# A change to a kernel

A Trainium2 kernel in Tile. Each change is traced through the code before it is run; then its result is given, and at the end why.

## The inputs

From the reference program:

~~~python
kernel_name = 'mk_gnn_ffn_d2_gnn_r8_5fb8da'
~~~

The reference program's inputs, by name, type and shape:

~~~text
x: float32 [6250, 256]
src: int32 [100000]
dst: int32 [100000]
L0_gnn_weight: float32 [256, 256]
L0_gnn_attn_l: float32 [4, 64]
L0_gnn_attn_r: float32 [4, 64]
L0_ffn_router_w1: float32 [256, 128]
L0_ffn_router_b1: float32 [128]
L0_ffn_router_w2: float32 [128, 6]
L0_ffn_router_b2: float32 [6]
L0_ffn_expert_w1: float32 [6, 256, 256]
L0_ffn_expert_b1: float32 [6, 256]
L0_ffn_expert_w2: float32 [6, 256, 256]
L0_ffn_expert_b2: float32 [6, 256]
L0_ffn_expert_w3: float32 [6, 256, 256]
L0_ffn_expert_b3: float32 [6, 256]
L1_gnn_W: float32 [256, 256]
L1_gnn_att_src: float32 [4, 64]
L1_gnn_att_dst: float32 [4, 64]
L1_gnn_bias: float32 [256]
L1_ffn_Wg: float32 [256, 8]
L1_ffn_bg: float32 [8]
L1_ffn_W1: float32 [8, 256, 1024]
L1_ffn_b1: float32 [8, 1024]
L1_ffn_W2: float32 [8, 1024, 256]
L1_ffn_b2: float32 [8, 256]
~~~

## The kernel

This version passes the check below. Parts that the changes do not touch are left out, as marked.

~~~python
from contextlib import ExitStack
from functools import partial
import concourse.bass as bass
import concourse.tile as tile
from concourse import mybir
from concourse._compat import with_exitstack
from concourse.masks import make_identity
F32 = mybir.dt.float32
BF16 = mybir.dt.bfloat16
I32 = mybir.dt.int32
AF = mybir.ActivationFunctionType
OP = mybir.AluOpType
AX = mybir.AxisListType
ET = mybir.EngineType
PSUM = bass.MemoryType.PSUM
DRAM = bass.MemoryType.DRAM
P = 128
# ... lines 18 to 26 left out
def gnn_moe_kernel(ctx: ExitStack, tc: tile.TileContext, a: dict, out: bass.AP):
    nc = tc.nc
    x, src, dst = a["x"], a["src"], a["dst"]
    N, D = x.shape
    NE = src.shape[0]
    H, C = a["L0_gnn_attn_l"].shape
# ... lines 33 to 37 left out
    SB = EB // 3
    assert D == H * C == 2 * P and NCK * P >= NR + 2 * EB and NT <= P
    keep = ctx.enter_context(tc.tile_pool(name="keep", bufs=1))
    whole = tc.tile_pool(name="whole", bufs=1)
# ... lines 42 to 52 left out
    eps = keep.tile([P, 1], F32, name="eps")
    nc.vector.memset(eps, LN_EPS)
# ... lines 55 to 83 left out
    before = keep.tile([P, P], F32, name="before")
    nc.vector.tensor_scalar(before, iota_f, pos, None, op0=OP.is_gt)
    def order(ep, ps, wp):
        def small():
# ... lines 88 to 96 left out
        ph = small()
# ... lines 98 to 107 left out
        run = ep.tile([P, NT + 1], F32, name="run")
        nc.vector.memset(run[:, 0:1], 0.0)
        nc.vector.tensor_tensor_scan(run[:, 1:], hist, zero, 0.0, OP.add, OP.add)
        pc = small()
# ... lines 112 to 120 left out
        for g in range(0, NT, 7):
            wv = wp.tile([P, 7, P], F32, name=f"win{g}")
            wins.append((g, wv))
            for t in range(7):
                nc.gpsimd.indirect_dma_start(
                    out=wv[:, t, :], out_offset=None, in_=up_d[:, :],
                    in_offset=bass.IndirectOffsetOnAxis(ap=row_i[:, g + t : g + t + 1], axis=0),
# ... lines 128 to 141 left out
        pn = small()
# ... lines 143 to 170 left out
        pt_ = small()
# ... lines 172 to 177 left out
        for g in range(0, NT, 7):
            pr_ = small()
# ... lines 180 to 183 left out
            pl = ep.tile(sv, F32, name="place", bufs=2)
            nc.vector.tensor_add(pl, pw, tot[:, 1:2, :].to_broadcast(sv))
            nc.vector.tensor_mul(pl, pl, hot[:, g : g + 7, :])
            nc.vector.tensor_reduce(rank[:, g : g + 7], pl, AX.X, OP.add)
        rank_i = ep.tile([P, NT], I32, name="rank_i")
        nc.vector.tensor_copy(rank_i, rank)
        def put(t):
            i = nc.gpsimd.indirect_dma_start(
                out=meta_d[:, :], out_offset=bass.IndirectOffsetOnAxis(ap=rank_i[:, t : t + 1], axis=0),
                in_=meta[:, t, :], in_offset=None,
            )
            tc.declare_no_dep(i.ins, group="metaputs", reason="each row is written once")
            tc.add_to_no_dep_group("metaputs", i.ins)
        yield [partial(put, t) for t in range(NT)]
    def sources(ep):
# ... lines 199 to 206 left out
        def take(t):
            nc.gpsimd.indirect_dma_start(
                out=idx[:, OFFS[t] : OFFS[t + 1]], out_offset=None, in_=flat,
                in_offset=bass.IndirectOffsetOnAxis(ap=start_i[:, t : t + 1], axis=0),
            )
        return [partial(take, t) for t in range(NT)]
    def room(ep, ps, bad):
# ... lines 214 to 216 left out
        while t < NT:
            u = t
            while u < NT and CAPS[u] == CAPS[t]:
# ... lines 220 to 232 left out
    def edges(ep, eps_p):
        rows = {}
        for name, v, pad in (("src", src, 0), ("dst", dst, -1)):
# ... lines 236 to 255 left out
            rows[name] = f
        nc.scalar.dma_start(dst_d.rearrange("(c p) e -> p c e", p=P), rows["dst"])
        for c in range(NCK):
            pt = eps_p.tile([P, 2, P], F32, name="pt", bufs=1)
            nc.tensor.transpose(pt[:, 0, :], rows["src"][:, c, :], ident)
            nc.tensor.transpose(pt[:, 1, :], rows["dst"][:, c, :], ident)
# ... lines 262 to 265 left out
        nc.vector.tensor_scalar(lifted, rows["dst"], 0.0, BIG, op0=OP.is_lt, op1=OP.mult)
        nc.vector.tensor_add(lifted, lifted, rows["dst"])
        nc.scalar.dma_start(up_d.rearrange("(c p) e -> p c e", p=P), lifted)
        nc.vector.tensor_copy(heads, rows["dst"][:, :, 0])
        return rows["dst"], lifted
# ... lines 271 to 316 left out
    def ln_moments(pool, xs, n):
        st = pool.tile([P, n, 6], F32, name="ln_st")
        mv = pool.tile([P, n, 2], F32, name="ln_mv")
        for i in range(n):
            nc.vector.bn_stats(st[:, i, :], xs[:, i, :])
            nc.vector.bn_aggr(mv[:, i, :], st[:, i, :])
        return mv, pool.tile([P, n], F32, name="ln_rs")
    def ln_finish(mv, rs):
        nc.scalar.activation(rs, mv[:, :, 1], AF.Sqrt, bias=eps)
        nc.vector.reciprocal(rs, rs)
    def ln_stats(pool, xs, n):
        mv, rs = ln_moments(pool, xs, n)
        ln_finish(mv, rs)
        return mv, rs
# ... lines 331 to 361 left out
    def gnn0():
# ... lines 363 to 365 left out
        with tc.tile_pool(name="g0", bufs=2) as pool, tc.tile_pool(name="g0w", bufs=1) as wp, \
                tc.tile_pool(name="g0p", bufs=2, space=PSUM) as psum:
            we = gat_weight(wp, a["L0_gnn_weight"], (a["L0_gnn_attn_r"], a["L0_gnn_attn_l"]))
            for g, n in groups:
                mv, rs = ln_stats(pool, x_all[:, g : g + n, :], n)
                hb = pool.tile([P, n, D + 2 * H], F32, name="hb")
                for i in range(n):
                    xT = pool.tile([P, 2, P], F32, name="xT", bufs=3)
                    ln_transposed(pool, psum, g + i, mv[:, i, 0:1], rs[:, i : i + 1], xT)
# ... lines 375 to 380 left out
    def takes0(pool, t0_d, a0_d, g, n):
        gt = pool.tile([P, n, D + H], F32, name="gt", bufs=3)
        al = pool.tile([P, n, H], F32, name="al", bufs=3)
        def take(out_t, tab, ids):
            nc.gpsimd.indirect_dma_start(out=out_t, out_offset=None, in_=tab[:, :],
                                         in_offset=bass.IndirectOffsetOnAxis(ap=ids, axis=0))
        steps = []
        for i in range(n):
            steps.append(partial(take, gt[:, i, :], t0_d, dst_i[:, g + i : g + i + 1]))
            steps.append(partial(take, al[:, i, :], a0_d, src_i[:, g + i : g + i + 1]))
# ... lines 391 to 400 left out
    def mixed0(pool, q):
        g, n, s, m = q["g"], q["n"], q["s"], q["m"]
        nc.vector.tensor_reduce(m, s, AX.X, OP.add)
        nc.vector.reciprocal(m, m)
# ... lines 405 to 420 left out
    NB = 256
    NTB = NB // P
    REG = NT * P + NB
    RW = D + 8
    C_WD, C_W1, C_E0, C_TOK, C_S, C_R = D, D + 1, D + 2, D + 3, D + 4, D + 5
    class Routed:
        def __init__(self, name, n_e, b_cols, keep_pool, ids, own=False):
# ... lines 428 to 433 stand in the diff
            kp = keep_pool
            rank = kp.tile([P, n_e], F32, name="rank")
            nc.gpsimd.iota(rank, pattern=[[-1, n_e]], base=n_e, channel_multiplier=0,
                           allow_small_or_imprecise_dtypes=True)
            reg = kp.tile([P, n_e], F32, name="reg")
            nc.gpsimd.iota(reg, pattern=[[REG, n_e]], base=0, channel_multiplier=0,
# ... lines 440 to 446 left out
            nc.vector.tensor_scalar_mul(posb, pos, float(NB))
# ... lines 448 to 457 left out
            self.blk = kp.tile([P, 2], F32, name="blk")
            nc.vector.memset(self.blk[:, 0:1], 0.0)
            nc.vector.memset(self.blk[:, 1:2], float(self.null_row))
            self.reg_b = kp.tile([P, n_e], F32, name="reg_b")
            nc.vector.tensor_scalar(self.reg_b, reg, posb, float(self.null_row), op0=OP.add, op1=OP.subtract)
            self.null = kp.tile([P, NTB, RW], F32, name="null")
# ... lines 464 to 472 stand in the diff
            bc = kp.tile([P, n_e, n_c + 1], F32, name="bc")
            nc.vector.tensor_copy(bc[:, :, :n_c], b_cols.rearrange("p (e m) -> p e m", e=n_e))
            nc.vector.tensor_copy(bc[:, :, n_c], rank)
            nc.sync.dma_start(self.cols_d.rearrange("(e p) m -> p e m", p=P), bc)
        def apart(self, ins, *groups):
            for k in groups:
                tc.declare_no_dep(ins.ins, group=f"{self.name}{k}", reason="other rows of the table")
        def choose(self, pool, g, n, rw, sc, pad):
# ... lines 481 to 486 left out
            for i in range(2):
                nc.vector.tensor_reduce(tops[:, i, :], sc, AX.X, OP.max)
                hot = hots[:, i]
                nc.vector.tensor_tensor(hot, sc, tops[:, i, :, None].to_broadcast(shape), OP.is_equal)
# ... lines 491 to 493 left out
                if i == 0:
                    nc.vector.scalar_tensor_tensor(sc, hot, -BIG, sc, op0=OP.mult, op1=OP.add)
# ... lines 496 to 508 left out
        def weigh(self, st):
            nc.scalar.activation(st["w2"], st["w2"], AF.Exp)
        def count(self, small, st):
            n, n_e = st["n"], self.n_e
            st["pp"] = pp = small[:, 288 : 288 + n * n_e]
            st["pt"] = pt = small[:, 352 : 352 + n_e]
            nc.tensor.matmul(pt, self.ones, st["cum"][:, n, :], start=True, stop=True)
            nc.tensor.matmul(pp, self.before, st["took"].rearrange("p t e -> p (t e)"), start=True, stop=False)
            nc.tensor.matmul(pp, self.ones, st["cum"][:, :n, :].rearrange("p t e -> p (t e)"), start=False, stop=True)
        def place(self, pool, st):
            n, n_e, rw, w2, hots, pp = st["n"], self.n_e, st["rw"], st["w2"], st["hots"], st["pp"]
# ... lines 520 to 522 left out
            nc.vector.reciprocal(w1, w1)
# ... lines 524 to 528 left out
            at = pool.tile(shape, F32, name="at")
            nc.vector.tensor_add(at, pp.rearrange("p (t e) -> p t e", e=n_e), base[:, None, :].to_broadcast(shape))
            nc.vector.tensor_mul(hots, hots, at[:, None, :, :].to_broadcast([P, 2, n, n_e]))
            slot_f = pool.tile([P, 2, n], F32, name="slot_f")
            nc.vector.tensor_reduce(slot_f, hots, AX.X, OP.add)
            slot = pool.tile([P, 2, n], I32, name="slot", bufs=3)
            nc.vector.tensor_copy(slot, slot_f)
# ... lines 536 to 541 stand in the diff
                    out=self.table[:, :],
# ... lines 543 to 550 stand in the diff
                r = nc.values_load(self.ends_i[0:1, e : e + 1], engines=[ET.SP], min_val=0,
                                   max_val=self.n_e * REG - NB)
# ... lines 553 to 560 stand in the diff
                ends = pool.tile([1, n_e], F32, name="ends")
                nc.vector.tensor_add(ends, self.cnt[0:1, :], self.reg[0:1, :])
                self.ends_i = pool.tile([1, n_e], I32, name="ends_i")
                nc.vector.tensor_copy(self.ends_i, ends)
            ci = pool.tile([P, n_e], I32, name="ci")
            nc.vector.tensor_scalar_add(ci, self.cnt, float(NB - 1 if last else 0))
            nc.vector.tensor_single_scalar(ci, ci, NB.bit_length() - 1, op=OP.arith_shift_right)
# ... lines 568 to 580 left out
            nc.vector.scalar_tensor_tensor(start, start, float(NB), self.reg_b, op0=OP.mult, op1=OP.add)
# ... lines 582 to 587 left out
        def written(self, pool, psum):
            pm = psum.tile([P, 2, NB], F32, name="pT", bufs=1 if self.own else 2)
            pl = pm[0:1, :, :P]
            for i in range(2):
                nc.tensor.transpose(pl[:, i, :], self.blk[:, i : i + 1], ident)
            li = pool.tile([1, 2, P], I32, name="li", bufs=6)
            nc.vector.tensor_copy(li, pl)
# ... lines 595 to 605 stand in the diff
            nc.sync.dma_start(ob, out_bias[bass.ds(e, 1), :].rearrange("e d -> (e d)").partition_broadcast(P))
            return e, xr, bcol, ob
        def turned(self, pool, psum, xn):
            pT = psum.tile([P, 2, NB], F32, name="pT", bufs=1 if self.own else 2)
            for i in range(NTB):
                for k in range(2):
                    nc.tensor.transpose(pT[:, k, i * P : (i + 1) * P], xn[:, i, k * P : (k + 1) * P], ident)
            xT = pool.tile([P, 2, NB], F32, name="bxT")
            nc.scalar.copy(xT, pT)
            return xT
        def places(self, pool, xr, bcol, j):
            w = pool.tile([P, NTB], F32, name="bw", bufs=4)
            first = pool.tile([P, NTB], F32, name="bfirst", bufs=4)
            nc.vector.tensor_scalar(first, xr[:, :, C_E0], bcol[:, self.n_c : self.n_c + 1], None, op0=OP.is_equal)
            nc.vector.tensor_mul(w, xr[:, :, C_WD], first)
            nc.vector.tensor_add(w, w, xr[:, :, C_W1])
            tok = pool.tile([P, NTB], I32, name="btok", bufs=6)
            off = pool.tile([P, NTB], F32, name="boff", bufs=4)
            nc.vector.tensor_scalar(off, xr[:, :, C_TOK], float(NT * P), float(j * NB), op0=OP.is_ge, op1=OP.mult)
            nc.vector.tensor_add(off, off, xr[:, :, C_TOK])
# ... lines 626 to 639 stand in the diff
                in_=y, in_offset=None,
            )
            self.apart(put, "parts")
            tc.add_to_no_dep_group(f"{self.name}parts", put.ins)
        def due(self, n_rows, last):
            return self.n_blocks if last else max(0, -(-(2 * n_rows - self.n_e * (NB - 1)) // NB))
    def ffn0(t0_d, a0_d, metas, order_pool):
        NX = a["L0_ffn_expert_w1"].shape[0]
        RH = a["L0_ffn_router_w1"].shape[1]
        with tc.tile_pool(name="f0", bufs=1) as fp, tc.tile_pool(name="f0r", bufs=2) as rp, \
                tc.tile_pool(name="f0w", bufs=4) as wp, tc.tile_pool(name="f0h", bufs=2) as hp, \
                tc.tile_pool(name="g0b", bufs=2) as gp:
            bc = fp.tile([P, NX, 4], F32, name="b12c")
            with tc.tile_pool(name="f0cp", bufs=1, space=PSUM) as psum:
# ... lines 654 to 660 left out
            rw2 = fp.tile([P, NX], F32, name="rw2")
            nc.scalar.dma_start(rw2, a["L0_ffn_router_w2"])
            rb2 = fp.tile([P, NX], F32, name="rb2")
            bcast_rows(rb2, a["L0_ffn_router_b2"])
            moe = Routed("f0", NX, bc.rearrange("p e m -> p (e m)"), fp, w_row)
            with tc.tile_pool(name="f0p", bufs=2, space=PSUM) as psum, \
                    tc.manual_schedule(engines={ET.SP, ET.PE, ET.Activation, ET.DVE, ET.Pool}):
                small = psum.tile([P, 512], F32, name="rt_small", bufs=1)
                def hidden(q):
                    n = q["n"] * P
                    ph = small[:, : 2 * P]
                    for k in range(2):
                        nc.tensor.matmul(ph[:, :n], rw1[:, k, :], q["xT"][:, k, :n], start=(k == 0), stop=(k == 1))
# ... lines 674 to 684 stand in the diff
                    nc.vector.tensor_reduce(m, sc, AX.X, OP.max)
                    nc.vector.tensor_sub(sc, sc, m[:, :, None].to_broadcast([P, n, NX]))
                    nc.scalar.activation(sc, sc, AF.Exp)
                def softmax(q):
                    n, sc, m = q["n"], q["sc"], q["sm"]
                    nc.vector.tensor_reduce(m, sc, AX.X, OP.add)
                    nc.vector.reciprocal(m, m)
                    nc.vector.tensor_mul(sc, sc, m[:, :, None].to_broadcast([P, n, NX]))
# ... lines 693 to 698 stand in the diff
                                             bias=sh[:, i : i + 1], scale=rs[:, i : i + 1])
                def turn(q):
                    n, rw = q["n"], q["rw"]
                    pT = psum.tile([P, 2, NB], F32, name="pT", bufs=2)
                    for i in range(n):
                        for k in range(2):
# ... lines 705 to 712 stand in the diff
                        nc.sync.dma_start(
                            w, a[f"L0_ffn_expert_w{i}"][bass.ds(e, 1)].rearrange("e (k p) h -> p (e k) h", p=P))
                        ws.append(w)
                    return dict(j=j, xr=xr, bcol=bcol, ob=ob, ws=ws)
                def layer(b, i):
                    hi = b["xT"] if i == 0 else b["h1"]
                    ho = b[f"h{i + 1}"] = hp.tile([P, 2, NB], F32, name=f"h{i + 1}")
                    ph = psum.tile([P, 2, NB], F32, name="ph", bufs=2)
                    for m in range(2):
                        for k in range(2):
                            nc.tensor.matmul(ph[:, m, :], b["ws"][i][:, k, m * P : (m + 1) * P], hi[:, k, :],
                                             start=(k == 0), stop=(k == 1))
                    for m in range(2):
                        nc.scalar.activation(ho[:, m, :], ph[:, m, :], AF.Relu,
                                             bias=b["bcol"][:, 2 * i + m : 2 * i + m + 1])
                def outer(b):
                    py = psum.tile([P, NTB, D], F32, name="py", bufs=2)
                    for i in range(NTB):
# ... lines 731 to 769 stand in the diff
                        if open_ is None:
                            m = sizes.pop(0)
                            open_ = dict(g=g, n=m, last=g + m == NT)
                            open_["rw"] = rp.tile([P, m, RW], F32, name="rw", bufs=3)
                            open_["sc"] = rp.tile([P, m, NX], F32, name="sc", bufs=3)
                            nc.vector.memset(open_["rw"][:, :, C_S:], 0.0)
                        o = g - open_["g"]
                        q1["rw"] = open_["rw"][:, o : o + n, :]
                        q1["sc"] = open_["sc"][:, o : o + n, :]
                        q1["closes"] = None
# ... lines 780 to 796 stand in the diff
                    if g3 is not None:
                        g3["li"] = moe.written(rp, psum)
                    q0, steps = None, []
                    if s < len(pairs):
                        q0, steps = takes0(gp, t0_d, a0_d, *pairs[s])
# ... lines 802 to 808 stand in the diff
                        extra, takes = takes[:k], takes[k:]
                    k = 8
                    lists = [steps, results, dispatch[:k], extra]
                    dispatch = dispatch[k:]
                    while any(lists):
                        for k, x in enumerate(lists):
                            if x:
                                if k == last_kind and k != 0:
# ... lines 817 to 833 stand in the diff
                    s += 1
            if takes is None:
                takes = sources(order_pool)
            for take in takes:
                take()
        return moe
    def gnn1(moe0):
# ... lines 841 to 845 left out
        with tc.tile_pool(name="g1w", bufs=1) as wp:
            with tc.tile_pool(name="g1", bufs=2) as pool, tc.tile_pool(name="g1p", bufs=2, space=PSUM) as psum:
                we = gat_weight(wp, a["L1_gnn_W"], (a["L1_gnn_att_src"], a["L1_gnn_att_dst"]))
                for g, n in groups:
# ... lines 850 to 861 left out
                    mv, rs = ln_stats(pool, x_all[:, g : g + n, :], n)
                    hb = pool.tile([P, n, CX], F32, name="hb")
                    for i in range(n):
                        xT = pool.tile([P, 2, P], F32, name="xT", bufs=3)
                        ln_transposed(pool, psum, g + i, mv[:, i, 0:1], rs[:, i : i + 1], xT)
# ... lines 867 to 876 left out
    def gather(pool, tab, t, between):
        K = CAPS[t]
        n_c = -(-K // CH)
        cuts = [K * c // n_c for c in range(n_c + 1)]
        own = pool.tile([P, D + 2 * H + D], F32, name="own", bufs=4)
        nc.gpsimd.indirect_dma_start(
            out=own, out_offset=None, in_=tab[:, :],
            in_offset=bass.IndirectOffsetOnAxis(ap=node_i[:, t : t + 1], axis=0),
        )
        gs = []
        for c in range(n_c):
            k0, m = cuts[c], cuts[c + 1] - cuts[c]
            g = pool.tile([P, CH, D + H], F32, name="g", bufs=5)
            for k in range(m):
                o = OFFS[t] + k0 + k
                nc.gpsimd.indirect_dma_start(
                    out=g[:, k, :], out_offset=None, in_=halves(tab),
                    in_offset=bass.IndirectOffsetOnAxis(ap=idx[:, o : o + 1], axis=0),
                )
                between()
            gs.append((g, k0, m))
        return dict(t=t, K=K, own=own, gs=gs)
    def scores(pool, q):
        W1 = D + H
        K, own, t = q["K"], q["own"], q["t"]
        adst = own[:, None, W1 : W1 + H]
# ... lines 903 to 905 left out
        nc.vector.tensor_add(lg[:, K : K + 1, :], own[:, None, D:W1], adst)
# ... lines 907 to 914 left out
    def shares(pool, weights, q):
# ... lines 916 to 919 left out
        nc.vector.reciprocal(den, den)
# ... lines 921 to 923 left out
    def messages(q, c):
        al, own = q["al"], q["own"]
        if c == 0:
            hv = own[:, :D].rearrange("p (h c) -> p h c", h=H)
# ... lines 928 to 931 left out
    def total(sums, q, c):
        po = sums[:, q["half"], :]
        if c == 0:
            nc.tensor.matmul(po, ident, q["own"][:, :D], start=True, stop=False)
# ... lines 936 to 938 left out
    def result(pool, sums, bias_b, q, x3):
        y = pool.tile([P, D], F32, name="att_y")
        nc.vector.tensor_add(y, sums[:, q["half"], :], bias_b)
        nc.vector.scalar_tensor_tensor(x3, y, 0.0, q["own"][:, D + 2 * H :], op0=OP.max, op1=OP.add)
    def general(tab, bias_b):
        W1 = D + H
        CX = D + 2 * H
        with tc.tile_pool(name="g1s", bufs=1) as sp, tc.tile_pool(name="g1k", bufs=1) as wk, \
                tc.tile_pool(name="g1kp", bufs=1, space=PSUM) as ps:
# ... lines 948 to 952 left out
            with tc.For_i(0, n_g, 1) as w:
                ws = bass.ds(w, 1)
                nc.sync.dma_start(st_, tab[bass.ds(w * P, P), :])
# ... lines 956 to 963 left out
                nc.vector.reciprocal(den, den)
# ... lines 965 to 968 left out
                nc.sync.dma_start(tab[bass.ds(w * P, P), CX:], st_[:, CX:])
    def process(wk, ps, tab, st_, den, wlo, wrow, t0):
# ... lines 971 to 973 left out
        nc.vector.tensor_single_scalar(sidx, src_i[:, bass.ds(t0, EB)], 2, op=OP.mult)
        dcol = wk.tile([P, EB], F32, name="dcol")
        nc.vector.tensor_scalar(dcol, dst_f[:, bass.ds(t0, EB)], wlo, None, op0=OP.subtract)
# ... lines 977 to 980 left out
        for s in range(3):
            g = wk.tile([P, SB, W1], F32, name=f"g{s}")
            for j in range(SB):
                i = s * SB + j
                nc.gpsimd.indirect_dma_start(
                    out=g[:, j, :], out_offset=None, in_=halves(tab),
                    in_offset=bass.IndirectOffsetOnAxis(ap=sidx[:, i : i + 1], axis=0),
                )
            gs.append(g)
            db = wk.tile([P, SB * P], F32, name="db")
            nc.sync.dma_start(
                db,
                dst_d[bass.ds(t0 + s * SB, SB), :].rearrange("t e -> (t e)").partition_broadcast(P),
            )
            st = wk.tile([P, SB * P], F32, name=f"st{s}")
            nc.vector.tensor_scalar(st, db, wrow, None, op0=OP.is_equal)
            mn = wk.tile([P, SB * P], F32, name="mn")
            nc.scalar.activation(mn, st, AF.Copy, bias=-BIG, scale=BIG)
            sts.append(st)
            mns.append(mn)
        cur = old[:, 1, :]
        for s in range(3):
            for q in range(0, SB, 2):
# ... lines 1004 to 1009 left out
                for h in range(H):
                    junk = wk.tile([P, 2 * P], F32, name="junk")
                    nc.vector.tensor_tensor_reduce(
                        junk, mns[s][:, q * P : (q + 2) * P], pa[:, h, :], 1.0, cur[:, h : h + 1],
                        OP.add, OP.max, nxt[:, h : h + 1],
                    )
                cur = nxt
        am = wk.tile([P, 2, H], F32, name="am")
        nc.vector.tensor_copy(am[:, 0, :], old[:, 0, :])
        nc.vector.tensor_add(am[:, 1, :], cur, old[:, 0, :])
# ... lines 1020 to 1050 left out
        nc.vector.tensor_copy(st_[:, D:W1], cur)
    def ffn1(tab, bias_b):
        NX, _, HD = a["L1_ffn_W1"].shape
        NM = HD // P
        with tc.tile_pool(name="f1", bufs=1) as fp, tc.tile_pool(name="f1r", bufs=2) as rp, \
                tc.tile_pool(name="f1w", bufs=2) as wp, tc.tile_pool(name="f1h", bufs=2) as hp, \
                tc.tile_pool(name="g1a", bufs=2) as ap_, \
                tc.manual_schedule(engines={ET.SP, ET.PE, ET.Activation, ET.DVE, ET.Pool}):
            with tc.tile_pool(name="f1cp", bufs=1, space=PSUM) as psum:
                b1c = bias_columns(fp, psum, a["L1_ffn_b1"], "b1")
            wg = fp.tile([P, 2, NX], F32, name="wg")
            nc.scalar.dma_start(wg, a["L1_ffn_Wg"].rearrange("(k p) h -> p k h", p=P))
            bg = fp.tile([P, NX], F32, name="bg")
            bcast_rows(bg, a["L1_ffn_bg"])
            moe = Routed("f1", NX, b1c, fp, node_s, own=True)
            with tc.tile_pool(name="f1p", bufs=2, space=PSUM) as psum:
                small = psum.tile([P, 512], F32, name="rt_small", bufs=1)
                weights = psum.tile([P, 2, 256], F32, name="weights", bufs=1)
                sums = psum.tile([P, 2, D], F32, name="sums", bufs=1)
                def gate(xT):
                    pl = small[:, 256 : 256 + NX]
# ... lines 1072 to 1079 stand in the diff
                    return dict(li=li, j=j, xr=xr, bcol=bcol, ob=ob, w1=w1)
                def fetch2(b):
                    e = moe.expert(b["li"], b["j"])
                    b["w2"] = w2 = wp.tile([P, NM, D], F32, name="w2")
                    nc.sync.dma_start(
                        w2, a["L1_ffn_W2"][bass.ds(e, 1)].rearrange("e (k p) h -> p (e k) h", p=P))
                def inner(b):
                    b["hT"] = hT = hp.tile([P, NM, NB], F32, name="hT")
                    for m0 in range(0, NM, 2):
                        ph = psum.tile([P, 2, NB], F32, name="ph", bufs=2)
# ... lines 1090 to 1094 left out
                        for q in range(2):
                            m = m0 + q
                            nc.scalar.activation(hT[:, m, :], ph[:, q, :], AF.Gelu, bias=b["bcol"][:, m : m + 1])
                def outer(b):
                    pys = []
                    for i in range(NTB):
                        py = psum.tile([P, D], F32, name="py", bufs=2)
                        for m in range(NM):
                            nc.tensor.matmul(py, b["hT"][:, m, i * P : (i + 1) * P], b["w2"][:, m, :],
                                             start=(m == 0), stop=(m == NM - 1))
                        pys.append(py)
                    return pys
                def plain(b):
                    xn = hp.tile([P, NTB, D], F32, name="bxn")
                    for i in range(NTB):
                        nc.scalar.activation(xn[:, i, :], b["xr"][:, i, :D], AF.Identity,
                                             bias=b["xr"][:, i, C_S : C_S + 1], scale=b["xr"][:, i, C_R : C_R + 1])
# ... lines 1112 to 1116 left out
                for g, n in parts:
                    grp = dict(g=g, n=n, last=(g, n) == parts[-1], pad=g + n == NT)
                    rows_in += min(n * P, N - g * P)
                    grp["due"] = moe.due(rows_in, grp["last"])
                    for i in reversed(range(n)):
                        seq.append((grp, i, i == 0))
                ready = []
                done = 0
                new = cur = prev = None
                q1 = q2 = None
                group = None
                outbox, sends, coming = [], [], []
                gap = fp.tile([1, 1], F32, name="gap")
                s = 0
                while s < len(seq) or ready or new or cur or prev or q1 or q2 or group or outbox or coming:
                    prev, cur = cur, new
                    new = fetch(*ready.pop(0)) if ready else None
                    if cur is not None:
                        fetch2(cur)
                    if q1 is not None:
                        scores(ap_, q1)
                    if prev is not None:
                        pys = outer(prev)
                    if q2 is not None:
                        grp, i = q2["grp"], q2["i"]
                        if "rw" not in grp:
                            grp["rw"] = rp.tile([P, grp["n"], RW], F32, name="rw", bufs=4)
                            grp["sc"] = rp.tile([P, grp["n"], NX], F32, name="sc", bufs=4)
                            nc.vector.memset(grp["rw"][:, :, C_R + 1 :], 0.0)
                        rw = grp["rw"]
                        result(ap_, sums, bias_b, q2, rw[:, i, :D])
                        mv, rs = ln_stats(rp, rw[:, i : i + 1, :D], 1)
                        if q1 is not None:
                            shares(ap_, weights, q1)
                        nc.vector.tensor_copy(rw[:, i, C_R : C_R + 1], rs)
                        nc.vector.scalar_tensor_tensor(rw[:, i, C_S : C_S + 1], mv[:, 0, 0:1], -1.0, rs,
                                                       op0=OP.mult, op1=OP.mult)
                        xn = rp.tile([P, D], F32, name="xn")
                        nc.vector.tensor_scalar(xn, rw[:, i, :D], mv[:, 0, 0:1], rs, op0=OP.subtract, op1=OP.mult)
                        pT = psum.tile([P, 2, NB], F32, name="pT", bufs=1)
# ... lines 1157 to 1160 left out
                    elif q1 is not None:
                        shares(ap_, weights, q1)
                    n_c = len(q1["gs"]) if q1 is not None else 0
                    if n_c:
                        messages(q1, 0)
                    if prev is not None:
                        for r in range(NTB):
                            sends.append(partial(moe.send, *moe.put(hp, prev, r, pys[r])))
                        prev = None
                    if new is not None:
                        xn_b = plain(new)
                    if cur is not None:
                        inner(cur)
                    if new is not None:
                        new["xT"] = moe.turned(hp, psum, xn_b)
                    if q2 is not None:
                        pl = gate(xT)
                    if group is not None:
                        st = moe.choose(rp, group["g"], group["n"], group["rw"], group["sc"], group["pad"])
                        moe.weigh(st)
                    if q2 is not None:
                        nc.vector.tensor_add(grp["sc"][:, i, :], pl[:, :NX], bg)
                    if n_c:
                        total(sums, q1, 0)
                    if group is not None:
                        moe.count(small, st)
                    if new is not None:
                        new["w"], new["tok"], new["first"] = moe.places(hp, new["xr"], new["bcol"], new["j"])
                    for c in range(1, n_c):
                        messages(q1, c)
                        total(sums, q1, c)
                    if group is not None:
                        slot = moe.place(rp, st)
                        moe.listed(rp, group["last"])
                        li = moe.written(rp, psum)
# ... lines 1196 to 1203 left out
                    while outbox:
                        nc.gpsimd.memset(gap, 0.0)
                        between()
                    ready, coming = ready + coming, []
                    outbox, sends = sends, []
                    if group is not None:
# ... lines 1210 to 1216 stand in the diff
                    s += 1
        with tc.tile_pool(name="f1o", bufs=3) as op_:
            for g, n in groups:
                y = op_.tile([P, 2, n, D], F32, name="yg")
                k = min(n, NFULL - g)
                for c in range(2):
                    r = c * moe.part + g * P
                    eng = nc.sync if c == 0 else nc.scalar
                    eng.dma_start(y[:, c, :k, :], moe.parts[r : r + k * P, :].rearrange("(t p) d -> p t d", p=P))
                    if k < n:
                        eng.dma_start(y[:NTAIL, c, k, :], moe.parts[r + k * P : r + k * P + NTAIL, :])
# ... lines 1228 to 1232 left out
    with tc.tile_pool(name="order", bufs=1) as order_pool, \
            tc.tile_pool(name="order_ps", bufs=1, space=PSUM) as order_psum:
        with tc.tile_pool(name="edges", bufs=1) as ep, tc.tile_pool(name="edges_ps", bufs=1, space=PSUM) as eps_p, \
                tc.tile_pool(name="windows", bufs=1) as windows:
# ... lines 1237 to 1247 left out
_INS = [
# ... lines 1249 to 1251 left out
    "L0_ffn_expert_w3", "L0_ffn_expert_b3", "L1_gnn_W", "L1_gnn_att_src", "L1_gnn_att_dst",
    "L1_gnn_bias", "L1_ffn_Wg", "L1_ffn_bg", "L1_ffn_W1", "L1_ffn_b1", "L1_ffn_W2", "L1_ffn_b2",
]
_OUT = ((6250, 256), "float32")
def kernel(**inputs):
# ... lines 1257 to 1269 left out
    return r.results[0]["out"]
~~~

## The check

Each version is built for the chip and then run in the instruction-level simulator with its race detector on. The run must end, and the outputs must be finite and agree with the reference within bounds. A version can fail by a data race, a semaphore race, a deadlock, NaN or inf, wrong values, a read of memory that it has not written, or a refusal by the build. The simulator fills memory that was never written with NaN and refuses most reads of bytes that still belong to an earlier tile. Tile gives a tile its slot at its first write; tiles of one tag take their slots in the order in which the code first writes them, while other ready work may be reordered; a deadlock over slots is found when the kernel is built.

## Change 1, to the kernel above

~~~diff
--- before.py
+++ after.py
@@ -428,6 +428,8 @@
             self.name, self.n_e, self.ids, self.own = name, n_e, ids, own
             self.n_blocks = (2 * N + n_e * (NB - 1)) // NB
             self.null_row = n_e * REG
+            self.round = 0
+            self.written_by = []
             self.part = NT * P + self.n_blocks * NB
             self.parts = dram.tile([2 * self.part, D], F32, name=f"{name}_parts")
             self.table = dram.tile([n_e * REG + NB, RW], F32, name=f"{name}_rows")
@@ -464,9 +466,9 @@
             nc.vector.memset(self.null, 0.0)
             for i in range(NTB):
                 nc.vector.tensor_scalar_add(self.null[:, i, C_TOK : C_TOK + 1], pos, float(NT * P + i * P))
-            nc.sync.dma_start(
+            self.written_by.append((0, nc.sync.dma_start(
                 self.table[self.null_row : self.null_row + NB, :].rearrange("(t p) d -> p t d", p=P), self.null
-            )
+            )))
             n_c = b_cols.shape[1] // n_e
             self.n_c = n_c
             self.cols_d = dram.tile([n_e * P, n_c + 1], F32, name=f"{name}_cols")
@@ -536,6 +538,8 @@
             nc.vector.tensor_add(self.cnt, self.cnt, st["pt"])
             return slot
         def scatters(self, n, rw, slot, pad):
+            self.round += 1
+            this = self.round
             def one(i, c):
                 np_ = NTAIL if pad and i == n - 1 else P
                 put = nc.gpsimd.indirect_dma_start(
@@ -543,8 +547,10 @@
                     out_offset=bass.IndirectOffsetOnAxis(ap=slot[:np_, c, i : i + 1], axis=0),
                     in_=rw[:np_, i, :], in_offset=None,
                 )
-                self.apart(put, "puts")
+                self.apart(put, "puts", "reads")
                 tc.add_to_no_dep_group(f"{self.name}puts", put.ins)
+                tc.add_to_no_dep_group(f"{self.name}puts{this}", put.ins)
+                self.written_by.append((this, put))
             return [partial(one, i, c) for i in range(n) for c in range(2)]
         def nulls(self):
             for e in range(self.n_e):
@@ -553,8 +559,9 @@
                 fill = nc.sync.dma_start(
                     self.table[bass.ds(r, NB), :].rearrange("(t p) d -> p t d", p=P), self.null
                 )
-                self.apart(fill, "puts")
+                self.apart(fill, "puts", "reads")
                 tc.add_to_no_dep_group(f"{self.name}puts", fill.ins)
+                self.written_by.append((self.round, fill))
         def listed(self, pool, last):
             n_e = self.n_e
             if last:
@@ -595,11 +602,17 @@
             return li
         def expert(self, li, j):
             return nc.values_load(li[0:1, 0, j : j + 1], engines=[ET.SP], min_val=0, max_val=self.n_e - 1)
-        def fetch(self, pool, li, j, out_bias):
+        def fetch(self, pool, li, j, out_bias, upto):
             e = self.expert(li, j)
             r = nc.values_load(li[0:1, 1, j : j + 1], engines=[ET.SP], min_val=0, max_val=self.null_row)
             xr = pool.tile([P, NTB, RW], F32, name="xr", bufs=4)
-            nc.sync.dma_start(xr, self.table[bass.ds(r, NB), :].rearrange("(t p) d -> p t d", p=P))
+            rows = nc.sync.dma_start(xr, self.table[bass.ds(r, NB), :].rearrange("(t p) d -> p t d", p=P))
+            self.apart(rows, *(f"puts{k}" for k in range(upto + 1, self.round + 1)))
+            for k, writer in self.written_by:
+                if k <= upto:
+                    tc.add_manual_dep(rows.ins, writer.ins.name, mybir.DependencyInfo(
+                        mybir.DependencyClass.Sync, mybir.DependencyReason.DATA), reason="the block's rows")
+            tc.add_to_no_dep_group(f"{self.name}reads", rows.ins)
             bcol = pool.tile([P, self.n_c + 1], F32, name="bcol", bufs=4)
             nc.sync.dma_start(bcol, self.cols_d[bass.ds(e * P, P), :])
             ob = pool.tile([P, D], F32, name="ob", bufs=4)
@@ -626,14 +639,19 @@
             nc.vector.scalar_tensor_tensor(tok, first, float(self.part), off, op0=OP.mult, op1=OP.add)
             return w, tok, first
         def put(self, pool, b, i, py):
-            y = pool.tile([P, D], F32, name="by", bufs=4 if self.own else 8)
+            y = self.drawn(pool, b, i, py)
+            self.finish(b, i, y)
+            return y, b["tok"][:, i : i + 1]
+        def drawn(self, pool, b, i, py):
+            y = pool.tile([P, D], F32, name="by", bufs=4 if self.own else 12)
+            nc.scalar.activation(y, py, AF.Copy, scale=b["w"][:, i : i + 1])
+            return y
+        def finish(self, b, i, y):
             w = b["w"][:, i : i + 1]
-            nc.scalar.activation(y, py, AF.Copy, scale=w)
             nc.vector.scalar_tensor_tensor(y, b["ob"], w, y, op0=OP.mult, op1=OP.add)
             if self.own:
                 nc.vector.scalar_tensor_tensor(y, b["xr"][:, i, :D], b["first"][:, i : i + 1], y,
                                                op0=OP.mult, op1=OP.add)
-            return y, b["tok"][:, i : i + 1]
         def send(self, y, tok):
             put = nc.gpsimd.indirect_dma_start(
                 out=self.parts[:, :], out_offset=bass.IndirectOffsetOnAxis(ap=tok, axis=0),
@@ -674,11 +692,14 @@
                     q["rh"] = rh = rp.tile([P, 2 * P], F32, name="rh")
                     nc.scalar.activation(rh[:, :n], ph[:, :n], AF.Relu, bias=rb1)
                 def logits(q):
-                    n, sc = q["n"], q["sc"]
+                    n = q["n"]
                     pl = small[:, 256 : 256 + n * NX]
                     for i in range(n):
                         nc.tensor.matmul(pl[:, i * NX : (i + 1) * NX], q["rh"][:, i * P : (i + 1) * P], rw2,
                                          start=True, stop=True)
+                def scored(q):
+                    n, sc = q["n"], q["sc"]
+                    pl = small[:, 256 : 256 + n * NX]
                     nc.vector.tensor_add(sc, pl.rearrange("p (t e) -> p t e", e=NX),
                                          rb2[:, None, :].to_broadcast([P, n, NX]))
                     q["sm"] = m = rp.tile([P, n], F32, name="sm")
@@ -693,6 +714,7 @@
                 def normal(q):
                     g, n, rw, mv, rs = q["g"], q["n"], q["rw"], q["mv"], q["rs"]
                     sh = rp.tile([P, n], F32, name="shift")
+                    nc.vector.reciprocal(rs, rs)
                     nc.vector.scalar_tensor_tensor(sh, mv[:, :, 0], -1.0, rs, op0=OP.mult, op1=OP.mult)
                     for i in range(n):
                         nc.scalar.activation(rw[:, i, :D], x_all[:, g + i, :], AF.Identity,
@@ -705,8 +727,8 @@
                             nc.tensor.transpose(pT[:, k, i * P : (i + 1) * P], rw[:, i, k * P : (k + 1) * P], ident)
                     q["xT"] = xT = rp.tile([P, 2, NB], F32, name="xT")
                     nc.scalar.copy(xT[:, :, : n * P], pT[:, :, : n * P])
-                def fetch(li, j):
-                    e, xr, bcol, ob = moe.fetch(hp, li, j, a["L0_ffn_expert_b3"])
+                def fetch(li, j, upto):
+                    e, xr, bcol, ob = moe.fetch(hp, li, j, a["L0_ffn_expert_b3"], upto)
                     ws = []
                     for i in (1, 2, 3):
                         w = wp.tile([P, 2, D], F32, name=f"w{i}")
@@ -731,39 +753,49 @@
                         for k in range(2):
                             nc.tensor.matmul(py[:, i, :], b["h2"][:, k, i * P : (i + 1) * P], b["ws"][2][:, k, :],
                                              start=(k == 0), stop=(k == 1))
-                    return [partial(moe.send, *moe.put(hp, b, i, py[:, i, :])) for i in range(NTB)]
+                    return [(b, i, moe.drawn(hp, b, i, py[:, i, :])) for i in range(NTB)]
                 pairs = [(t, min(2, NT - t)) for t in range(0, NT, 2)]
-                sizes = [4, 8, 8, 8, 8, 8, 4, 1]
+                sizes = [8, 4, 8, 8, 8, 8, 4, 1]
                 assert sum(sizes) == NT
                 gap = fp.tile([1, 1], F32, name="gap")
                 metas, takes = list(metas), None
                 ready, coming, new = [], [], []
-                results, dispatch = [], []
+                results, dispatch, drawn = [], [], []
                 done = rows_in = 0
                 q1 = q2 = q3 = open_ = g1 = g2 = g3 = None
                 s, last_kind = 0, None
-                while s < len(pairs) or ready or coming or new or q1 or q2 or q3 or g1 or g2 or g3 or results \
+                while s < len(pairs) or ready or coming or new or q1 or q2 or q3 or g1 or g2 or g3 or drawn \
                         or dispatch or metas:
                     cur, new = new, [fetch(*b) for b in ready[:2]]
                     ready = ready[2:]
-                    if q2 is not None:
-                        ln_finish(q2["mv"], q2["rs"])
+                    for b, i, y in drawn:
+                        moe.finish(b, i, y)
+                        results.append(partial(moe.send, y, b["tok"][:, i : i + 1]))
+                    drawn = []
+                    for b in cur:
+                        layer(b, 0)
+                    if q3 is not None:
+                        logits(q3)
+                        scored(q3)
+                    if g2 is not None:
+                        moe.weigh(g2["st"])
+                        moe.count(small, g2["st"])
                     if q1 is not None:
                         heads0(gp, q1)
-                    if q3 is not None:
-                        logits(q3)
-                    if g2 is not None:
-                        moe.weigh(g2["st"])
-                    for b in cur:
-                        layer(b, 0)
                     if q2 is not None:
                         normal(q2)
+                        turn(q2)
+                    for b in cur:
+                        layer(b, 1)
+                    if q2 is not None:
+                        hidden(q2)
                     if g2 is not None:
-                        moe.count(small, g2["st"])
                         g2["slot"] = moe.place(rp, g2["st"])
                         moe.listed(rp, g2["last"])
                     if g1 is not None:
                         g1["st"] = moe.choose(rp, g1["g"], g1["n"], g1["rw"], g1["sc"], g1["last"])
+                    if q3 is not None:
+                        softmax(q3)
                     if q1 is not None:
                         mixed0(gp, q1)
                         g, n = q1["g"], q1["n"]
@@ -780,17 +812,9 @@
                         if o + n == open_["n"]:
                             q1["closes"], open_ = open_, None
                         q1["mv"], q1["rs"] = ln_moments(rp, x_all[:, g : g + n, :], n)
-                    if q3 is not None:
-                        softmax(q3)
+                        nc.scalar.activation(q1["rs"], q1["mv"][:, :, 1], AF.Sqrt, bias=eps)
                     for b in cur:
-                        layer(b, 1)
-                    if q2 is not None:
-                        turn(q2)
-                    sent = []
-                    for b in cur:
-                        sent += outer(b)
-                    if q2 is not None:
-                        hidden(q2)
+                        drawn += outer(b)
                     for b in new:
                         b["w"], b["tok"], b["first"] = moe.places(hp, b["xr"], b["bcol"], b["j"])
                         b["xT"] = moe.turned(hp, psum, b["xr"])
@@ -802,7 +826,7 @@
                     if takes is None and not metas:
                         takes = sources(order_pool)
                     extra = []
-                    k = 0 if s < 10 else 2 if done < moe.n_blocks else 6
+                    k = 0 if s < 10 else 1 if done < moe.n_blocks else 6
                     if metas:
                         extra, metas = metas[:k], metas[k:]
                     elif takes:
@@ -817,17 +841,19 @@
                                     nc.gpsimd.memset(gap, 0.0)
                                 x.pop(0)()
                                 last_kind = k
-                    results = sent
+                    results = []
                     if g2 is not None:
                         dispatch += moe.scatters(g2["n"], g2["rw"], g2["slot"], g2["last"])
                         if g2["last"]:
                             moe.nulls()
                     if not dispatch:
                         ready, coming = ready + coming, []
+                    if g2 is not None:
+                        g2["round"] = moe.round
                     if g3 is not None:
                         rows_in += min(g3["n"] * P, N - g3["g"] * P)
                         due = max(done, moe.due(rows_in, g3["last"]))
-                        coming += [(g3["li"], j) for j in range(done, due)]
+                        coming += [(g3["li"], j, g3["round"]) for j in range(done, due)]
                         done = due
                     g1, g2, g3 = q3["closes"] if q3 is not None else None, g1, g2
                     q1, q2, q3 = q0, q1, q2
@@ -1072,8 +1098,8 @@
                     for k in range(2):
                         nc.tensor.matmul(pl[:, :NX], xT[:, k, :], wg[:, k, :], start=(k == 0), stop=(k == 1))
                     return pl
-                def fetch(li, j):
-                    e, xr, bcol, ob = moe.fetch(hp, li, j, a["L1_ffn_b2"])
+                def fetch(li, j, upto):
+                    e, xr, bcol, ob = moe.fetch(hp, li, j, a["L1_ffn_b2"], upto)
                     w1 = wp.tile([P, 2, HD], F32, name="w1")
                     nc.sync.dma_start(
                         w1, a["L1_ffn_W1"][bass.ds(e, 1)].rearrange("e (k p) h -> p (e k) h", p=P))
@@ -1210,7 +1236,7 @@
                         outbox += moe.scatters(group["n"], group["rw"], slot, group["pad"])
                         if group["last"]:
                             moe.nulls()
-                        coming = [(li, j) for j in range(done, max(done, group["due"]))]
+                        coming = [(li, j, moe.round) for j in range(done, max(done, group["due"]))]
                         done = max(done, group["due"])
                     group = q2["grp"] if q2 is not None and q2["end"] else None
                     q1, q2 = q0, q1
~~~

### Trace

**Step 1. Hunks in order.**
- `Routed.__init__`: adds `round` and `written_by`, and records the null-block DMA as round 0.
- `scatters`: raises `round`. Each put is apart from `puts` and `reads`, and joins `puts` and `puts{this}`.
- `nulls`: the fill is apart from `reads` too, and recorded.
- `fetch`: takes `upto`. The table read is apart from rounds above `upto`, gets Sync edges to writers up to `upto`, and joins `reads`.
- `put` is split into `drawn` (Activation) and `finish` (DVE). `by` goes from 8 to 12 buffers when not `own`.
- `logits` is split from `scored`. `normal` does the reciprocal of `rs`.
- `outer` returns triples, and `sizes` starts 8, 4.
- The ffn0 loop is reordered, and the Sqrt moves to the q1 stage.
- `extra` is 1 instead of 2. A round travels with `coming`. ffn1 passes `moe.round`.

**Step 2. Are all puts up to `upto` traced before the read that names them?** Puts are recorded only when `one` runs. In ffn0, `coming` joins `ready` only under `if not dispatch`, and a group's scatters enter `dispatch` one trip before its `coming`. Group 0 (8 tiles, 16 scatters) enters `dispatch` at the end of trip 8. Eight go at trip 9 and eight at trip 10, but group 1's eight are added before the test, so `ready` takes group 0's blocks only at trip 11. Their fetches are at trips 12 and 13. In ffn1 `while outbox` drains before `ready, coming = ready + coming, []`. Every required writer exists by then.

**Step 3. Is `upto` the right round?** `g2["round"] = moe.round` follows g2's `scatters`, and the same dict is g3 next trip. ffn1 reads `moe.round` straight after its `scatters`. Both match the counted rows.

**Step 4. Can a later put touch a block read without an order?** `due` is ceil((2n − n_e·255)/256), a lower bound on full blocks. With 6 experts it gives 3, 7, 15, 23, 31, 39, 43, then all 54. Full blocks receive no further rows, because slots only grow with `cnt`. One awkward place exists: group 6 is g3 in the trip where group 7 is g2, and `listed` for 7 precedes `written` for 6. That list then contains group 7's blocks. Only j below 43 is used, and those entries were set by `listed` for group 6 if the list appends. The deciding lines are left out. Blocks fetched over several groups by a running `done` need a stable prefix anyway, and `self.blk` persists across calls.

**Step 5. Nulls.** The fill covers `ends` to `ends + NB`, above all real rows. It is issued before the last scatters, at different addresses. It is not in any `puts{k}`, so an earlier-round read keeps its automatic edge to it. Last-round reads get the manual Sync edge. A partial last block therefore waits for both. The Trainium skill's page on DMA says that queue order does not order a DMA reading what another wrote and only the completion semaphore does; the Sync edges supply that wait. A read of a full block and the fill are disjoint.

**Step 6. Reads before later puts.** The puts drop the WAR edge through `reads`. The rows differ by step 4. Blocks at `null_row` are written only in round 0, whose writer is always at most `upto`.

**Step 7. PSUM `small`.** `hidden(q2)` now falls between `count` and `place`. It writes columns 0..255, while `pp` is 288..335 and `pt` 352..357. Its `start=True` clears bits of the whole bank, but the Trainium skill's PSUM page says that only bits are cleared, not data. `pp`'s two matmuls are adjacent in `count`, so no open group is cut. `scored` reads 256..267 before `count`. DVE and Activation reads against PE writes in this one tile are ordered by Tile's bank tracking. The data survives.

**Step 8. Layer norm.** `nc.scalar.activation(q1["rs"], ...)` writes `ln_rs` at trip s. `nc.vector.reciprocal(rs, rs)` at s+1 precedes the shift and scale. One tile per trip with 2 buffers covers that life. Nothing else in the loop reads `rs` un-inverted, since `ln_finish` was removed there.

**Step 9. Softmax.** It now follows `choose(g1)`. g1's `sc` was closed by an earlier trip's q3, whose `softmax` finished in that trip. `closes` is passed on at the end of the trip, after this `softmax`. `sm` is still one tile per trip.

**Step 10. `rw`/`sc`, 3 buffers.** Group 3 opens at trip 11 and needs group 0's slot, whose last put is at trip 10. Group 4 opens at 15 (group 1 ends at 11), group 5 at 19 (group 2 ends at 16), group 6 at 23 (group 3 ends at 20), and group 7 at 25 (group 4 ends at 24). `li` with 6 buffers: group 6's at trip 29 reuses group 0's, fetched at 12 and 13. None collides.

**Step 11. Block tiles.** A block fetched at trip s is drawn at s+1 and finished at s+2. `bw` has 4: `places` at s+2 comes after `finish`. `btok` has 6: the send goes at s+2 and reuse is at s+3. `by` has 12: at most 8 are live.
`ob` has 4, and two blocks a trip are fetched. At s+2, `fetch` writes the slot of block s before `finish` of block s is traced. Does this close a cycle? The SP DMA waits for the DVE `finish`. That needs `y` (PE, Activation at s+1), `w` and the old `ob`, all fed by SP work ahead of the waiting DMA. DVE work ahead of it at s+1 needs the `xr` and `bcol` of s+1, also earlier on SP. Each engine has its own stream, so SP stalls briefly and proceeds. A cycle would need `finish` to depend on SP work behind the waiting DMA, which the printed lines do not show.

**Step 12. Loop end.** `drawn` in the condition forces another trip. `finish` fills `results` there, and `while any(lists)` empties it in that trip, so `results = []` drops nothing. `metas` go one by one, then six, and stay in the condition.

**Step 13. Operands and space.** `finish` uses SBUF operands on DVE, and `drawn` reads PSUM on Activation, as before. In `own` mode `put` gives the same two parts in sequence and returns the same pair. `by` grows by 4 × 1 KiB = 4 KiB; the total cannot be formed from printed lines. Groups named before they have members already occur with `metaputs`.

**Step 14. Weighing.** The riskiest access is the table read unordered with later rounds' puts; `if k <= upto` with the Sync edge, together with full blocks only, closes it. The remaining doubts are the `ob` slot wait, the 4 KiB and the unseen prefix of `listed`. The forecast is that the version will pass.

Verdict before the run: it passes the check (chance of passing: 73 in 100).

### Result

The version passed the check.

## Why change 1 passed

A near version failed with a data race:

~~~text
RaceCondition: Single-core race (core 0)
READ(f0_rows_1420) without proper synchronization with prior op WRITE(f0_rows_1420) that updates DMASW6_49 to 176, but this READ only waited on DMASW6_49 >= 160. Both are SDMA packets (numbered per (queue, engine) ring, over the whole run, in the order their producers registered them): prior is packet #86 on SWDGE queue 0 (qPoolDynamic) engine 0; current is packets on HWDGE queue of SP (qSPDynamicHW) engines 0,1,2,3,4,5,6,7,8,9,10,11,12,13,14,15 (#23 on engine 0): different DMA queues, and nothing but a waited semaphore orders packets across queues. Remedy: wait the earlier DMA's semaphore bef [cut]
[cut]
~~~

From that version to this one:

~~~diff
--- before.py
+++ after.py
@@ -430,4 +430,5 @@
             self.null_row = n_e * REG
             self.round = 0
+            self.written_by = []
             self.part = NT * P + self.n_blocks * NB
             self.parts = dram.tile([2 * self.part, D], F32, name=f"{name}_parts")
@@ -466,7 +467,7 @@
             for i in range(NTB):
                 nc.vector.tensor_scalar_add(self.null[:, i, C_TOK : C_TOK + 1], pos, float(NT * P + i * P))
-            nc.sync.dma_start(
+            self.written_by.append((0, nc.sync.dma_start(
                 self.table[self.null_row : self.null_row + NB, :].rearrange("(t p) d -> p t d", p=P), self.null
-            )
+            )))
             n_c = b_cols.shape[1] // n_e
             self.n_c = n_c
@@ -550,4 +551,5 @@
                 tc.add_to_no_dep_group(f"{self.name}puts", put.ins)
                 tc.add_to_no_dep_group(f"{self.name}puts{this}", put.ins)
+                self.written_by.append((this, put))
             return [partial(one, i, c) for i in range(n) for c in range(2)]
         def nulls(self):
@@ -560,4 +562,5 @@
                 self.apart(fill, "puts", "reads")
                 tc.add_to_no_dep_group(f"{self.name}puts", fill.ins)
+                self.written_by.append((self.round, fill))
         def listed(self, pool, last):
             n_e = self.n_e
@@ -606,4 +609,8 @@
             rows = nc.sync.dma_start(xr, self.table[bass.ds(r, NB), :].rearrange("(t p) d -> p t d", p=P))
             self.apart(rows, *(f"puts{k}" for k in range(upto + 1, self.round + 1)))
+            for k, writer in self.written_by:
+                if k <= upto:
+                    tc.add_manual_dep(rows.ins, writer.ins.name, mybir.DependencyInfo(
+                        mybir.DependencyClass.Sync, mybir.DependencyReason.DATA), reason="the block's rows")
             tc.add_to_no_dep_group(f"{self.name}reads", rows.ins)
             bcol = pool.tile([P, self.n_c + 1], F32, name="bcol", bufs=4)
~~~

The easiest place to break is the table read in `fetch`. It must wait for every scatter up to `upto`, yet stay free of later ones. `self.apart(rows, *(f"puts{k}" for k in range(upto + 1, self.round + 1)))` removes the later ones. The loop over `self.written_by` with `if k <= upto` puts back a `DependencyClass.Sync` edge to each earlier writer.

The near version had the groups without that list. Its message names a READ of `f0_rows_1420` on qSPDynamicHW against a WRITE on qPoolDynamic that raises DMASW6_49 to 176, while the read waited only for 160. The gap of 16 is one DMA's completion. `self.table` is named `f"{name}_rows"`, so the pair is likely the `xr` load and one `put` in `one`. A likely mechanism is that automatic tracking lost an earlier put behind later exempt ones; the tracker's code is not printed.

The deciding rule is in the message, and the Trainium skill's DMA page agrees: queue order does not order a DMA that reads what another wrote, and a wait for the writer's completion semaphore does. The excluded later rounds write other rows: `due` admits only blocks already full until the last group, whose reads wait for all rounds and the fill.

On a chip. No chip run of this version is shown, and a pass in the simulator leaves that open.

The trace in hindsight. Steps 2, 3 and 5 decided it: all writers exist before the read, the round is the right one, and the Sync edges supply the wait. Step 4 justifies the exempted rounds. Recounted: `due` of 3, 7, 15, 23, 31, 39, 43, 54; group 0 drained at trip 10 and fetched at trips 12 and 13; columns 256..267, 288..335 and 352..357 in `small`. Step 4 rests on left-out lines of `listed`. Step 5's "keeps its automatic edge to it" is a guess about the builder; the near run makes such edges doubtful, but the fill and a full block are disjoint. The pass settles for the checker the `ob` slot wait, the 4 KiB growth and the list prefix.

To carry over. When a table's reads and scatters are exempted from each other by groups, check that each read still has an explicit synchronising edge to every scatter whose rows it needs, and that exempted scatters hit other rows.
